# A change to a kernel

A Trainium2 kernel in raw Bass. Each change is traced through the code before it is run; then its result is given, and at the end why.

## The inputs

From the reference program:

~~~python
kernel_name = 'mk_macaron_d1_jaxref_r4_a3cb0b'
~~~

The reference program's inputs, by name, type and shape:

~~~text
L0_attn_x: float32 [2, 2048, 256]
L0_attn_Wq: float32 [256, 256]
L0_attn_bq: float32 [256]
L0_attn_Wk: float32 [256, 1024]
L0_attn_bk: float32 [1024]
L0_attn_Wv: float32 [256, 1024]
L0_attn_bv: float32 [1024]
L0_attn_Wo: float32 [1024, 256]
L0_attn_bo: float32 [256]
L0_attn_Wc: float32 [16, 64]
L0_ffn_W_r: float32 [256, 256]
L0_ffn_W_k: float32 [256, 256]
L0_ffn_W_v: float32 [256, 256]
L0_ffn_mu_r: float32 [256]
L0_ffn_mu_k: float32 [256]
~~~

## The kernel

This version passes the check below. Parts that the changes do not touch are left out, as marked.

~~~python
import concourse.bass as bass
# ... lines 2 to 9 stand in the diff
    BATCH = qk_scratch.shape[0]
    T = x.shape[0] // BATCH
    KT = C // P
    CH = 512
    NCH = T // CH
    BPC = CH // P
    NBLK = T // P
    HEADS, LAT = 16, 64
    HD = C // HEADS
    PAIRS = HEADS // 2
    PRODUCTS = ((0, 0), (0, 1), (0, 2), (1, 0), (1, 1), (2, 0))
    QROWS = len(PRODUCTS) * HD + 1
    SCALE = LAT ** -0.5
# ... lines 23 to 27 left out
    for c in range(NCH):
        UNITS += [(c, j, 0, False) for j in range(BPC * c)]
        UNITS += [(c, BPC * c + i, P * i, True) for i in range(BPC)]
    NU = len(UNITS)
# ... lines 32 to 34 left out
    NDIAG = NCH * BPC
    NP_BUF = 4
    PV_LAG = 3
    GROUPS = NCH // 2
    assert NU % NP_BUF == 0 and NU % 2 == 0
    ctx = ExitStack()
# ... lines 41 to 54 stand in the diff
        ones = sb("ones", [P, 32])
        head_rows = sb("head_rows", [P, KT, HEADS], bf16)
        eps_half = sb("eps_half", [P, BPC])
        tri = sb("tri", [P, P])
        x_sb = sb("x_sb", [P, NBLK, C])
        slots = sb("slots", [P, PAIRS, NBLK * P])
        stats = sb("stats", [P, 2, BPC, 6])
        mv = sb("mv", [P, 2, BPC, 2])
        rstd = sb("rstd", [P, 2, BPC])
        kmax4, kmax, over = sb("kmax4", [HEADS, NCH]), sb("kmax", [HEADS, 1]), sb("over", [HEADS, 1])
# ... lines 65 to 74 stand in the diff
            flat = t[:].rearrange("p a b -> p (a b)")[:, 2 * k:2 * (k + n)].bitcast(fp32)
            return flat.rearrange("p (a b) -> p a b", a=shape[0])
        W = CH * KT
        xn = [view(qs[0], i * W, W, (BPC, C)) for i in range(2)]
        x_r = [view(qs[1], i * W, W, (KT, CH)) for i in range(2)]
        x_k = [view(ks[0], i * W, W, (KT, CH)) for i in range(2)]
        diff = view(ks[1], 0, W, (KT, CH))
# ... lines 82 to 104 stand in the diff
        dve_step, waited = sem("dve_step"), sem("waited")
        stats_ready, rstd_ready, xn_ready = sem("stats_ready"), sem("rstd_ready"), sem("xn_ready")
        pool_step = sem("pool_step")
        xnt_made, xnt_copied = sem("xnt_made"), sem("xnt_copied")
        mixed = sem("mixed")
        gate_made, gate_ready = sem("gate_made"), sem("gate_ready")
        k_made, k_relu, kact_ready = sem("k_made"), sem("k_relu"), sem("kact_ready")
        ffn_made, ffn_read, ffn_added = sem("ffn_made"), sem("ffn_read"), sem("ffn_added")
        q_made, kp_made, v_made = sem("q_made"), sem("kp_made"), sem("v_made")
        q_copied, kp_copied, squares = sem("q_copied"), sem("kp_copied"), sem("squares")
        rounded = sem("rounded")
        v_stored, q_split, k_split = sem("v_stored"), sem("q_split"), sem("k_split")
        q_saved, k_saved = sem("q_saved"), sem("k_saved")
        norms_made, norms_read = sem("norms_made"), sem("norms_read")
        bound_inputs, bound_ready, shift_ready, shift_saved = (
            sem("bound_inputs"), sem("bound_ready"), sem("shift_ready"), sem("shift_saved"))
        over_ready, over_counted, flag_ready = sem("over_ready"), sem("over_counted"), sem("flag_ready")
        pair_loaded = [sem(f"pair_loaded{i}") for i in range(2)]
        ones_rows = sem("ones_rows")
        scored, exped, masked, summed, valued = sem("scored"), sem("exped"), sem("masked"), sem("summed"), sem("valued")
        y_copied, den_made, den_copied = sem("y_copied"), sem("den_made"), sem("den_copied")
        den_sent, den_back, rden_made, rden_sent, rden_back = (
            sem("den_sent"), sem("den_back"), sem("rden_made"), sem("rden_sent"), sem("rden_back"))
        y_scaled, bo_added, o_made, o_added = sem("y_scaled"), sem("bo_added"), sem("o_made"), sem("o_added")
        g_loaded, g_scored, g_read, g_max, g_sent, g_step = (
            sem("g_loaded"), sem("g_scored"), sem("g_read"), sem("g_max"), sem("g_sent"), sem("g_step"))
        LN_TURNS, FFN_TURNS = 3 * NCH, 2 * NCH
        V_TILES = NBLK * HEADS * LAT // CH
        def ln(b, st, c):
            return b * LN_TURNS + (st * NCH + c)
        def ff(b, w, c):
            return b * FFN_TURNS + (w * NCH + c)
        def the_pair_before(pp):
            return nc.s_assert_within(pp * 2 - 1, 0, PAIRS - 1,
                                      skip_runtime_bounds_check_because="the first turn is left out")
        def wait_alone(eng, s, count):
            eng.wait_ge(s, count)
            eng.sem_inc(waited, 1)
        G_TURNS, G_STEPS = 2 * NBLK, 4
        g_part = sb("g_part", [P, NCH + 1])
        g_diag = probs[0][:, 0, 0:P]
        g_top = sb("g_top", [P, 1])
        g_shift = sb("g_shift", [P, 2, NBLK], bf16)
        def g_turn(b, p, i):
            return (b * PAIRS + p) * G_TURNS + i
        O_BANKS = 6
# ... lines 151 to 153 left out
        def _(sp):
            for s, n in ((q_saved, 16), (k_saved, 16), (g_sent, 16), (den_sent, 48)):
                sp.sem_inc(s, n)
            def load_x0(c):
                rows = x[c * CH:(c + 1) * CH, :].rearrange("(n p) c -> p n c", p=P)
                sp.dma_start(x_sb[:, c * BPC:(c + 1) * BPC, :], rows).then_inc(x_loaded[c], 16)
            load_x0(0)
            sp.dma_start(wk_raw, wk_t).then_inc(wk_loaded, 16)
            sp.dma_start(b_k_raw[:], bk).then_inc(wk_loaded, 16)
            sp.wait_ge(wc_zeroed, 1)
            for i in range(2):
                sp.dma_start(wc_pair[i * LAT:(i + 1) * LAT, i * HD:(i + 1) * HD], wc_t).then_inc(wc_loaded, 16)
# ... lines 166 to 177 stand in the diff
            def load_pair(b, p, par):
                for s, (qp, kp) in enumerate(PRODUCTS):
                    rows = slice(s * HD, (s + 1) * HD)
                    sp.dma_start(qs[par][rows, :, :], part_rows(b, p, 0, qp)).then_inc(pair_loaded[par], 16)
                    sp.dma_start(ks[par][rows, :, :], part_rows(b, p, 1, kp)).then_inc(pair_loaded[par], 16)
                src = shift_scratch[b, bass.ds(p * 2, 2), :].rearrange("(o h) t -> o h t", o=1)
                sp.dma_start(qs[par][QROWS - 1:QROWS, :, :], src).then_inc(pair_loaded[par], 16)
                sp.dma_start(vb[par][:].rearrange("p a b -> p (a b)"),
                             slots[:, bass.ds(p, 1), :].rearrange("p o n -> p (o n)")).then_inc(pair_loaded[par], 16)
            def reciprocals(n):
                for g in range(GROUPS):
                    sp.wait_ge(den_copied, n * GROUPS + (2 + g + 1))
                    sp.dma_start(den_scratch[g], den[0:P:32, g, :]).then_inc(den_sent, 16)
                sp.wait_ge(den_sent, n * (16 * GROUPS) + (16 * GROUPS + 48))
                sp.dma_start(den_c[:], den_scratch.rearrange("g r (a c) -> (g r a) c", c=2 * T // P)).then_inc(den_back, 16)
                sp.wait_ge(rden_made, n + 1)
                sp.dma_start(rden_scratch.rearrange("g r (a c) -> (g r a) c", c=2 * T // P), rden_c[:]).then_inc(rden_sent, 16)
                sp.wait_ge(rden_sent, n * 16 + 16)
                sp.wait_ge(y_scaled, n + 1)
                for h in range(2):
                    src = rden_scratch.rearrange("g (c h) n -> h (g c) n", h=2)[h:h + 1]
                    sp.dma_start(rden[h * LAT:(h + 1) * LAT, :, :],
                                 src.to_broadcast([LAT, NCH, CH])).then_inc(rden_back, 16)
            def load_x(row, c):
                rows = x[bass.ds(row * T + c * CH, CH), :].rearrange("(n p) c -> p n c", p=P)
                sp.dma_start(x_sb[:, c * BPC:(c + 1) * BPC, :], rows).then_inc(x_loaded[c], 16)
            with sp.Fori(0, BATCH) as b:
                for c in range(NCH):
                    for what, parts, split, saved in ((0, q_parts, q_split, q_saved), (1, k_parts, k_split, k_saved)):
                        sp.wait_ge(split, b * NCH + (c + 1))
                        dst = qk_scratch[b, what, :, :, c * CH:(c + 1) * CH].rearrange("s (f p) t -> p (s f) t", p=P)
                        sp.dma_start(dst, parts.rearrange("p s f t -> p (s f) t")).then_inc(saved, 16)
                sp.wait_ge(shift_ready, b + 1)
                sp.dma_start(shift_scratch[b], shift).then_inc(shift_saved, 16)
# ... lines 212 to 216 left out
                general = sp.value_load(flag[0:1, 0:1], min_val=0, max_val=HEADS)
                with sp.If(general > 0):
                    with sp.Fori(0, PAIRS) as p:
                        for s, (qp, kp) in enumerate(PRODUCTS):
# ... lines 221 to 224 left out
                        dst = shift_scratch[b, bass.ds(p * 2, 2), :].rearrange("h (n p) -> p h n", p=P)
                        with nc.allow_non_contiguous_dma(reason="a column of maxima becomes a row"):
                            sp.dma_start(dst, g_shift[:]).then_inc(g_sent, 16)
                        wait_alone(sp, g_sent, (b * PAIRS + p) * 16 + 32)
                with sp.Else():
                    sp.sem_inc(g_loaded, PAIRS * len(PRODUCTS) * 32)
                    sp.sem_inc(g_sent, PAIRS * 16)
                wait_alone(sp, v_stored, b * V_TILES + V_TILES // 2)
# ... lines 233 to 238 stand in the diff
                        wait_alone(sp, valued, n * NU + (NU + NP_BUF))
                        with sp.If(pp < PAIRS // 2 - 1):
                            later = nc.s_assert_within(pp * 2 + (par + 2), 0, PAIRS - 1,
# ... lines 242 to 247 stand in the diff
                    sp.dma_start(rows, x_sb[:, c * BPC:(c + 1) * BPC, :]).then_inc(out_stored[c], 16)
                    wait_alone(sp, out_stored[c], b * 16 + 16)
                    with sp.If(b < BATCH - 1):
                        row = nc.s_assert_within(b + 1, 0, BATCH - 1,
# ... lines 252 to 257 stand in the diff
            def transposes(b, st, c):
                pe.wait_ge(xn_ready, ln(b, st, c) + 1)
                pe.wait_ge(xnt_copied, ln(b, st, c) + 1)
                for ft in range(KT):
                    for i in range(BPC):
                        last = nc.tensor.transpose(pa[:, ft, i * P:(i + 1) * P], xn[c % 2][:, i, ft * P:(ft + 1) * P],
                                                   ident[:])
                last.then_inc(xnt_made, 1)
            def ffn(b, w):
                for c in range(NCH):
                    if w == 1 and c == NCH - 1:
                        with pe.If(b < BATCH - 1):
# ... lines 270 to 272 left out
                    if w == 1 and c == 0:
                        pe.wait_ge(o_added, b * NBLK + NBLK)
                    for mt in range(KT):
                        for kt in range(KT):
                            last = mm(pb[:, mt, :], w_k[:, kt, mt * P:(mt + 1) * P], x_k[c % 2][:, kt, :],
                                      start=kt == 0, stop=kt == KT - 1)
                    last.then_inc(k_made, 1)
                    pe.wait_ge(gate_ready, ff(b, w, c) + 1)
                    for i in range(BPC):
                        for kt in range(KT):
                            last = mm(pc[:, i // 2, (i % 2) * C:(i % 2 + 1) * C], x_r[c % 2][:, kt, i * P:(i + 1) * P],
                                      w_r[:, kt, :], start=kt == 0, stop=kt == KT - 1)
                    last.then_inc(gate_made, 1)
# ... lines 286 to 289 left out
                    elif c == NCH - 1:
                        with pe.If(b < BATCH - 1):
# ... lines 292 to 294 left out
                    for i in range(BPC):
                        for kt in range(KT):
                            last = mm(pd[:, i // 2, (i % 2) * C:(i % 2 + 1) * C], kact[c % 2][:, kt, i * P:(i + 1) * P],
                                      w_v[:, kt, :], start=kt == 0, stop=kt == KT - 1)
                    last.then_inc(ffn_made, 1)
            def value_tile(b, half, c, i):
# ... lines 301 to 309 stand in the diff
                    turn = b * NCH + c
                    pe.wait_ge(xnt_copied, ln(b, 1, c) + 1 + 1)
                    if c == 0:
                        pe.wait_ge(k_relu, ff(b, 0, NCH - 1) + 1 + 1)
# ... lines 314 to 326 stand in the diff
                        for i in range(2):
                            value_tile(b, 0, c, 2 * what + i)
                    pe.wait_ge(squares, turn * 2 + 2)
                    for what in range(2):
                        for ft in range(KT):
                            last = mm(pb[0:HEADS, what, :], head_rows[:, ft, :], sq[what][:, ft, :],
                                      start=ft == 0, stop=ft == KT - 1)
                    last.then_inc(norms_made, 1)
                    if c + 2 < NCH:
                        transposes(b, 1, c + 2)
                for c in range(NCH):
                    for i in range(BPC):
                        value_tile(b, 1, c, i)
                    if c == 0:
                        pe.wait_ge(over_ready, b + 1)
                        wait_alone(pe, norms_read, (b + 1) * NCH)
                        mm(pb[0:1, 0, 0:1], over[:], ones[0:HEADS, 0:1], start=True, stop=True)\
                            .then_inc(over_counted, 1)
            def score(n, par, u):
                c, j, off, _ = UNITS[u]
                pe.wait_ge(exped, n * NU + (u + 1))
                for h in range(2):
                    last = mm(scores[u % 2][:, h, off:], ks[par][0:QROWS, h, j * P:(j + 1) * P],
                              qs[par][0:QROWS, h, c * CH + off:(c + 1) * CH], start=True, stop=True)
                last.then_inc(scored, 1)
            def value(n, par, u):
# ... lines 353 to 359 left out
                for h in range(2):
                    last = mm(pc[h * LAT:(h + 1) * LAT, c % 2, off:], vb[par][:, j, h * LAT:(h + 1) * LAT],
                              probs[u % NP_BUF][:, h, off:], start=u in FIRST, stop=u in LAST)
                last.then_inc(valued, 1)
            def denominators(n, g):
                last_unit = LAST[2 * g + 1]
                pe.wait_ge(summed, n * NU + (last_unit + NP_BUF + 1))
                pe.wait_ge(den_copied, n * GROUPS + (g + 1))
                for r in range(4):
                    last = mm(pd[32 * r:32 * (r + 1), g, :], ones[:], acc[2 * g + r // 2][:, r % 2, :],
                              start=True, stop=True)
                last.then_inc(den_made, 1)
            pe.wait_ge(ident_set, 1)
            pe.sem_inc(valued, NP_BUF)
            pe.sem_inc(den_made, GROUPS)
            pe.wait_ge(wk_loaded, 32)
            pe.wait_ge(wc_loaded, 32)
            for p in range(PAIRS):
                if p == PAIRS // 2:
                    transposes(0, 0, 0)
                for ct in range(KT):
                    mm(pc[:, ct, p * 2 * HD:(p + 1) * 2 * HD], wk_raw[:, p, ct * P:(ct + 1) * P], wc_pair[:],
                       start=True, stop=True)
            per = P // (2 * HD)
            for p in range(PAIRS):
                r = p % per
                last = mm(pb[32 * r:32 * (r + 1), 0, p // per:p // per + 1], wc_pair[:], b_k_raw[:, p:p + 1],
                          start=True, stop=True)
            last.then_inc(kc_done, 1)
# ... lines 389 to 398 stand in the diff
                with pe.If(general > 0):
                    with pe.Fori(0, PAIRS) as p:
                        loads = len(PRODUCTS) * 32
                        wait_alone(pe, g_loaded, (b * PAIRS + p) * loads + loads)
                        for i in range(G_TURNS):
                            h, blk = divmod(i, NBLK)
                            pe.wait_ge(g_read, g_turn(b, p, i) + 1)
                            for k in range(blk // BPC + 1):
                                width = min(CH, (blk + 1) * P - k * CH)
                                last = mm(banks[k][:, 0:width], qs[0][0:QROWS - 1, h, blk * P:(blk + 1) * P],
                                          ks[0][0:QROWS - 1, h, k * CH:k * CH + width], start=True, stop=True)
                            last.then_inc(g_scored, 1)
# ... lines 411 to 414 left out
                def arrived(n_half, par):
                    pe.wait_ge(pair_loaded[par], n_half * LOADS + LOADS)
# ... lines 417 to 419 left out
                with pe.Fori(0, PAIRS // 2) as pp:
                    n0 = b * PAIRS + pp * 2
                    for v in range(2 * NU - PV_LAG):
# ... lines 423 to 427 left out
                        if v == 5:
                            with pe.If(pp > 0):
                                denominators(n0 - 1, GROUPS - 1)
                        if v % NU == LAST[1] + 2:
                            denominators(n0 + v // NU, 0)
                        if v == NU + 5:
                            denominators(n0, GROUPS - 1)
# ... lines 435 to 437 left out
                            value(n0 + 1, 1, NU - PV_LAG + k)
                            score(n0 + 2, 0, k)
                    with pe.Else():
# ... lines 441 to 446 stand in the diff
                for first in range(0, NBLK, O_BANKS):
                    blks = range(first, min(first + O_BANKS, NBLK))
                    for p in range(PAIRS):
                        if first == 0:
                            pe.wait_ge(y_scaled, b * PAIRS + (p + 1) + 1)
                        for blk in blks:
                            if p == 0 and first > 0:
                                pe.wait_ge(o_added, b * NBLK + (blk - O_BANKS + 1))
                            last = mm(banks[2 + blk % O_BANKS][:, 0:C], slots[:, p, blk * P:(blk + 1) * P],
                                      w_o[:, p, :], start=p == 0, stop=p == PAIRS - 1)
                            if p == PAIRS - 1:
                                last.then_inc(o_made, 1)
# ... lines 459 to 461 left out
        @block.scalar
        def _(act):
            A = nc.scalar.activation
# ... lines 465 to 472 stand in the diff
                        with act.If(b < BATCH - 1):
                            copy_xnt(b + 1, 0, 0)
                    act.wait_ge(k_made, ff(b, w, c) + 1)
                    if c >= 2:
                        act.wait_ge(ffn_made, ff(b, w, c - 1))
                    A(kact[c % 2][:], pb[:], ACT.Relu).then_inc(k_relu, 1)
                    act.wait_ge(k_relu, ff(b, w, c) + 1 + 1)
                    A(kact[c % 2][:], kact[c % 2][:], ACT.Square).then_inc(kact_ready, 1)
# ... lines 481 to 483 left out
                    A(gate[c % 2].rearrange("p (a b) c -> p a (b c)", a=2), pc[:], ACT.Sigmoid).then_inc(gate_ready, 1)
# ... lines 485 to 491 left out
            def y_copy(n, p, c):
                act.wait_ge(valued, n * NU + (LAST[c] + NP_BUF + 1))
                dst = slots[:, bass.ds(p, 1), c * CH:(c + 1) * CH].rearrange("p o n -> p (o n)")
                A(dst, pc[:, c % 2, :], ACT.Copy).then_inc(y_copied, 1)
            def den_copy(n, g):
                act.wait_ge(den_made, n * GROUPS + (g + GROUPS + 1))
                act.wait_ge(den_sent, n * (16 * GROUPS) + 48)
                A(den[:, g, :], pd[:, g, :], ACT.Copy).then_inc(den_copied, 1)
            for s in (xnt_copied, gate_ready, k_relu):
# ... lines 501 to 504 left out
            copy_xnt(0, 0, 0)
            act.wait_ge(kc_done, 1)
            A(w_kc[:], pc[:, :, 0:C], ACT.Copy).then_inc(kc_copied, 1)
# ... lines 508 to 516 stand in the diff
                            (pb, qf, b_q, q_made, q_copied, q_parts, q_saved),
                            (pc, kf, b_kc, kp_made, kp_copied, k_parts, k_saved))):
                        act.wait_ge(made, turn + 1)
                        if c > 0:
                            act.wait_ge((q_split, k_split)[what], turn)
                        for mt in range(KT):
                            last = A(dst[:, mt, :], src[:, mt, :], ACT.Identity, bias=bias[:, mt:mt + 1])
                        last.then_inc(copied, 1)
# ... lines 525 to 528 left out
                        A(high[:, 0], dst, ACT.Copy).then_inc(rounded, 1)
# ... lines 530 to 533 left out
                    for what, (src, copied) in enumerate(((qf, q_copied), (kf, kp_copied))):
                        act.wait_ge(copied, turn + 1)
                        A(sq[what], src, ACT.Square).then_inc(squares, 1)
# ... lines 537 to 539 left out
                A(qnorm, qnorm, ACT.Sqrt, scale=kmax[:, 0:1]).then_inc(bound_ready, 1)
                with act.Fori(0, PAIRS // 2) as pp:
                    n0 = b * PAIRS + pp * 2
                    for s in range(2 * NU):
                        par, u = divmod(s, NU)
# ... lines 545 to 571 left out
        def _(pool):
# ... lines 573 to 586 left out
            g.affine_select(out=hr, in_=hr, compare_op=ALU.is_ge, fill=0.0, base=0,
                            pattern=[[P, KT], [-HD, HEADS]], channel_multiplier=1).then_inc(pool_step, 1)
            pool.wait_ge(pool_step, 5)
            g.affine_select(out=hr, in_=hr, compare_op=ALU.is_ge, fill=0.0, base=HD - 1,
                            pattern=[[-P, KT], [HD, HEADS]], channel_multiplier=-1).then_inc(consts_set, 1)
            def ln_power(b, st, c):
                turn = ln(b, st, c)
                wait_alone(pool, stats_ready, turn + 1)
                g.tensor_scalar(rstd[:, c % 2, :], mv[:, c % 2, :, 1], EPS, None, ALU.add).then_inc(pool_step, 1)
                pool.wait_ge(pool_step, turn + 6)
# ... lines 597 to 608 stand in the diff
                wait_alone(pool, q_saved, b * (16 * NCH) + 16 * NCH + 16)
                wait_alone(pool, bo_added, (b + 1) * NBLK)
                for i in range(2):
                    g.memset(ks[i][QROWS - 1:QROWS, :, :], 1.0).then_inc(ones_rows, 1)
                    wait_alone(pool, ones_rows, b * 2 + (i + 1))
                def scale_y(n, p):
                    pool.wait_ge(rden_back, n * 32 + 32)
                    pool.wait_ge(y_copied, n * NCH + (NCH + 2))
                    y = slots[:, bass.ds(p, 1), :].rearrange("p o n -> p (o n)")
                    g.tensor_tensor(y, y, rden[:].rearrange("p a b -> p (a b)"), ALU.mult).then_inc(y_scaled, 1)
                with pool.Fori(0, PAIRS // 2) as pp:
                    n0 = b * PAIRS + pp * 2
                    for par in range(2):
                        for u, (c, j, off, diag) in enumerate(UNITS):
                            if diag:
                                wait_alone(pool, exped, (n0 + par) * NU + (u + 3))
# ... lines 625 to 640 left out
        def _(dve):
            v = nc.vector
            count = [0]
            def link(b, ins, alone=False):
                count[0] += 1
                ins.then_inc(dve_step, 1)
                (wait_alone if alone else type(dve).wait_ge)(dve, dve_step, b * STEPS + count[0])
            def ln_stats(b, st, c, ahead=False):
# ... lines 649 to 652 left out
                else:
                    dve.wait_ge(o_added, b * NBLK + (c + 1) * BPC)
                for i in range(BPC):
                    last = v.bn_stats(stats[:, c % 2, i, :], x_sb[:, c * BPC + i, :])
                link(b - 1 if ahead else b, last, alone=True)
                for i in range(BPC):
                    last = v.bn_aggr(mv[:, c % 2, i, :], stats[:, c % 2, i, :])
                last.then_inc(stats_ready, 1)
            def ln_apply(b, st, c):
# ... lines 662 to 665 left out
                for i in range(BPC):
                    last = v.tensor_scalar(xn[c % 2][:, i, :], x_sb[:, c * BPC + i, :], mv[:, c % 2, i, 0:1],
                                           rstd[:, c % 2, i:i + 1], ALU.subtract, ALU.mult)
                last.then_inc(xn_ready, 1)
            def mix(b, w, c, ahead=False):
                cur, old = xnt[c % 2], xnt[(c + 1) % 2]
                now = b - 1 if ahead else b
                dve.wait_ge(xnt_copied, ln(b, 2 * w, c) + 1 + 1)
# ... lines 674 to 680 left out
                for dst, mu in ((x_r, mur), (x_k, muk)):
                    for kt in range(KT):
                        last = v.scalar_tensor_tensor(dst[c % 2][:, kt, :], diff[:, kt, :], mu[:, kt:kt + 1],
                                                      cur[:, kt, 0:CH], ALU.mult, ALU.add)
                last.then_inc(mixed, 1)
            def add_ffn(b, w, c):
# ... lines 687 to 694 left out
                ins = v.tensor_tensor(xc, xc, prod, ALU.add)
                ins.then_inc(ffn_added, 1)
            def normalise(b, st, c, ahead=False):
                ln_stats(b, st, c, ahead)
                ln_apply(b, st, c)
            def ffn(b, w):
                normalise(b, 2 * w, 2)
                for c in range(NCH):
# ... lines 703 to 707 left out
                        normalise(b, 1, c + 3 - NCH)
                    elif c >= 2:
                        with dve.If(b < BATCH - 1):
# ... lines 711 to 717 stand in the diff
                dst = slots[:, half * per:(half + 1) * per, blk * P:(blk + 1) * P]
                v.tensor_tensor(dst, pd[:, tile % 2, :].rearrange("p (a b) -> p a b", a=per),
                                b_val[:, half * CH:(half + 1) * CH].rearrange("p (a b) -> p a b", a=per),
                                ALU.add).then_inc(v_stored, 1)
            dve.sem_inc(summed, NP_BUF)
            for s in (ffn_read, mixed, g_read):
                dve.sem_inc(s, 1)
            normalise(0, 0, 0)
            normalise(0, 0, 1)
# ... lines 727 to 736 stand in the diff
                        normalise(b, 1, NCH - 1)
                    for what, (src, parts, split) in enumerate(((qf, q_parts, q_split), (kf, k_parts, k_split))):
                        dve.wait_ge(rounded, turn * 2 + (what + 1))
                        link(b, v.tensor_tensor(rest[what][:], src, parts[:, 0], ALU.subtract))
                        link(b, v.tensor_copy(parts[:, 1], rest[what][:]))
                        v.tensor_tensor(parts[:, 2], rest[what][:], parts[:, 1], ALU.subtract).then_inc(split, 1)
                        if what == 1:
                            dve.wait_ge(norms_made, turn + 1)
                            v.tensor_copy(qnorm[:, c * CH:(c + 1) * CH], pb[0:HEADS, 0, :])
# ... lines 746 to 751 stand in the diff
                    store_v(b, 1, 0, i)
                dve.wait_ge(bound_ready, b + 1)
                v.tensor_scalar(shift, qnorm, -MARGIN, None, ALU.mult).then_inc(shift_ready, 1)
                link(b, v.tensor_reduce(kmax4[:, 0:1], qnorm, AX.X, ALU.max))
                v.tensor_scalar(over[:], kmax4[:, 0:1], SAFE, None, ALU.is_gt).then_inc(over_ready, 1)
                for i in range(2, BPC):
                    store_v(b, 1, 0, i)
                dve.wait_ge(over_counted, b + 1)
                v.tensor_copy(flag[:], pb[0:1, 0, 0:1]).then_inc(flag_ready, 1)
                wait_alone(dve, flag_ready, b + 1)
                for c in range(1, NCH):
                    for i in range(BPC):
                        store_v(b, 1, c, i)
                general = dve.value_load(flag[0:1, 0:1], min_val=0, max_val=HEADS)
                with dve.If(general > 0):
                    with dve.Fori(0, PAIRS) as p:
                        wait_alone(dve, g_sent, (b * PAIRS + p) * 16 + 16)
                        for i in range(G_TURNS):
                            h, blk = divmod(i, NBLK)
                            k, low = blk // BPC, blk % BPC * P
                            turn = g_turn(b, p, i)
                            def g_link(ins, step):
                                ins.then_inc(g_step, 1)
# ... lines 775 to 784 left out
                            last = v.tensor_scalar(g_shift[:, h, blk:blk + 1], g_top[:], -1.0, None, ALU.mult)
                            last.then_inc(g_read, 1)
# ... lines 787 to 795 left out
                with dve.Fori(0, PAIRS // 2) as pp:
                    n0 = b * PAIRS + pp * 2
                    for par in range(2):
                        n = n0 + par
                        for u, (c, j, off, diag) in enumerate(UNITS):
# ... lines 801 to 804 left out
                            if u in FIRST:
                                dve.wait_ge(den_made, n * GROUPS + (c // 2 + 1))
                                v.tensor_copy(acc[c][:], probs[u % NP_BUF][:]).then_inc(summed, 1)
                            else:
                                dve.wait_ge(summed, n * NU + (u + NP_BUF))
                                a = acc[c][:, :, off:]
                                v.tensor_tensor(a, a, probs[u % NP_BUF][:, :, off:], ALU.add).then_inc(summed, 1)
# ... lines 812 to 818 left out
                dve.wait_ge(bo_added, (b + 1) * NBLK)
                for blk in range(NBLK):
                    dve.wait_ge(o_made, b * NBLK + (blk + 1))
# ... lines 822 to 831 left out
def _layout(inputs):
# ... lines 833 to 838 left out
    return {
# ... lines 840 to 842 left out
        "wq": rows(a["attn_Wq"]), "bq": cols(a["attn_bq"]),
        "wk_t": rows(a["attn_Wk"].T), "bk": cols(a["attn_bk"]), "wc_t": np.ascontiguousarray(a["attn_Wc"].T),
        "wv": rows(a["attn_Wv"]), "bv": a["attn_bv"].reshape(1, -1), "wo": rows(a["attn_Wo"]),
        "bo": a["attn_bo"].reshape(1, -1),
    }
def kernel(**inputs):
# ... lines 849 to 851 left out
    batch, t, c = inputs["L0_attn_x"].shape
    heads = 16
    arrays = {f"in_{k}": v for k, v in _layout(inputs).items()}
    nc = bacc.Bacc("TRN2", target_bir_lowering=False, num_devices=1)
    ins = [nc.dram_tensor(f"in_{k}", arrays[f"in_{k}"].shape, mybir.dt.from_np(arrays[f"in_{k}"].dtype),
# ... lines 857 to 865 stand in the diff
~~~

## The check

Each version is built for the chip and then run in the instruction-level simulator with its race detector on. The run must end, and the outputs must be finite and agree with the reference within bounds. A version can fail by a data race, a semaphore race, a deadlock, NaN or inf, wrong values, a read of memory that it has not written, or a refusal by the build. The simulator fills memory that was never written with NaN and refuses most reads of bytes that still belong to an earlier tile. The race detector takes semaphore waits and drains, with what follows from them, as order. Queue order serves between TensorE's matmuls and transposes, except in the row-tile case below; on another engine it does not order a compute instruction's write after an earlier compute instruction's read, whatever the distance. It also counts as data races, when nothing orders them, two engines on one PSUM bank and 32-partition quadrant, reads included; two matmuls from different row tiles of one tiling mode into one bank and quadrant; and two Pool instructions in which different Q7 cores both read or both write the same 16 partitions, the cores being counted from each operand's start partition. A wait on an engine's compute instruction covers its earlier compute instructions. Most reads of SBUF or PSUM bytes last written under another tensor's name are refused, padding included.

## Change 1, to the kernel above

~~~diff
--- before.py
+++ after.py
@@ -2,8 +2,8 @@
 from concourse import mybir
 from contextlib import ExitStack
 def macaron_block(nc, x, out, ffn_wr, ffn_wk, ffn_wv, mu_r, mu_k, wq, bq, wk_t, bk, wc_t, wv, bv, wo, bo,
-                  qk_scratch, shift_scratch, den_scratch, rden_scratch):
-    fp32, bf16, i32 = mybir.dt.float32, mybir.dt.bfloat16, mybir.dt.int32
+                  qk_scratch, wqk_low_scratch, wval_low_scratch, shift_scratch, den_scratch, rden_scratch):
+    fp32, f32r, bf16, i32 = mybir.dt.float32, mybir.dt.float32r, mybir.dt.bfloat16, mybir.dt.int32
     ALU, ACT, AX = mybir.AluOpType, mybir.ActivationFunctionType, mybir.AxisListType
     P = 128
     C = wq.shape[2]
@@ -41,14 +41,21 @@
     with ctx:
         def sb(name, shape, dt=fp32):
             return ctx.enter_context(nc.sbuf_tensor(name, shape, dt))
+        def region(name, size):
+            sb(name, [P, size // 4])
+            return nc.sbuf_base - size
+        def place(name, shape, dt, at):
+            return nc.alloc_sbuf_tensor_at(name, shape, dt, offset=at)
         def sem(name):
             return ctx.enter_context(nc.semaphore(name))
         w_r, w_k, w_v = sb("w_r", [P, KT, C]), sb("w_k", [P, KT, C]), sb("w_v", [P, KT, C])
         mur, muk = sb("mur", [P, KT]), sb("muk", [P, KT])
-        w_q, b_q = sb("w_q", [P, KT, C]), sb("b_q", [P, KT])
-        w_kc, b_kc = sb("w_kc", [P, KT, C]), sb("b_kc", [P, KT])
-        w_val, b_val = sb("w_val", [P, KT, HEADS * LAT]), sb("b_val", [P, HEADS * LAT])
-        w_o, b_o = sb("w_o", [P, PAIRS, C]), sb("b_o", [P, C])
+        w_q, b_q = sb("w_q", [P, KT, C], f32r), sb("b_q", [P, KT])
+        w_kc, b_kc = sb("w_kc", [P, KT, C], f32r), sb("b_kc", [P, KT])
+        w_val, b_val = sb("w_val", [P, KT, HEADS * LAT], f32r), sb("b_val", [P, HEADS * LAT])
+        wo_bytes = region("wo_bytes", 4 * PAIRS * C)
+        w_o, b_o = place("w_o", [P, PAIRS, C], fp32, wo_bytes), sb("b_o", [P, C])
+        w_val_low = place("w_val_low", [P, KT, HEADS * LAT], f32r, wo_bytes)
         b_k_raw = sb("b_k_raw", [P, PAIRS])
         wc_pair = sb("wc_pair", [P, 2 * HD])
         ident = sb("ident", [P, P])
@@ -65,10 +72,17 @@
         flag = sb("flag", [1, 1], i32)
         qs = [sb(f"qs{i}", [P, 2, T], bf16) for i in range(2)]
         ks = [sb(f"ks{i}", [P, 2, T], bf16) for i in range(2)]
-        vb = [sb(f"vb{i}", [P, NBLK, P]) for i in range(2)]
+        TILE = 4 * KT * CH
+        XNT = -(-4 * KT * (CH + 2) // 32) * 32
+        v_bytes = region("v_bytes", max(4 * 2 * NBLK * P, 2 * (XNT + TILE)))
+        vb = [place(f"vb{i}", [P, NBLK, P], fp32, v_bytes + i * 4 * NBLK * P) for i in range(2)]
         probs = [sb(f"probs{i}", [P, 2, CH]) for i in range(NP_BUF)]
-        acc = [sb(f"acc{i}", [P, 2, CH]) for i in range(NCH)]
-        den = sb("den", [P, GROUPS, CH])
+        acc_bytes = region("acc_bytes", NCH * 4 * 2 * CH)
+        acc = [place(f"acc{i}", [P, 2, CH], fp32, acc_bytes + i * 4 * 2 * CH) for i in range(NCH)]
+        den_bytes = region("den_bytes", 4 * GROUPS * CH)
+        den = place("den", [P, GROUPS, CH], fp32, den_bytes)
+        w_q_low = place("w_q_low", [P, KT, C], f32r, den_bytes)
+        w_kc_low = place("w_kc_low", [P, KT, C], f32r, den_bytes + 4 * KT * C)
         den_c, rden_c = sb("den_c", [P, 2 * T // P]), sb("rden_c", [P, 2 * T // P])
         rden = sb("rden", [P, NCH, CH])
         def view(t, k, n, shape):
@@ -82,23 +96,29 @@
         prod = view(ks[1], W, W, (BPC, C))
         kact = [probs[i] for i in range(2)]
         gate = [probs[2 + i][:].rearrange("p a (b c) -> p (a b) c", b=BPC // KT) for i in range(2)]
-        xnt = [vb[i][:].rearrange("p a b -> p (a b)")[:, 0:KT * (CH + 2)].rearrange("p (a b) -> p a b", a=KT)
-               for i in range(2)]
-        xt = [t[:] for t in acc]
+        xnt_at = [v_bytes + i * (XNT + TILE) for i in range(2)]
+        xnt = [place(f"xnt{i}", [P, KT, CH + 2], fp32, xnt_at[i])[:] for i in range(2)]
+        x_high = [place(f"x_high{i}", [P, KT, CH], f32r, acc_bytes + i * TILE) for i in range(NCH)]
+        x_low = [place(f"x_low{i}", [P, KT, CH], f32r, xnt_at[i % 2] + (XNT if i < 2 else 0)) for i in range(NCH)]
         qf, kf = view(qs[1], 0, W, (KT, CH)), view(qs[1], W, W, (KT, CH))
         q_parts = ks[0][:].rearrange("p a b -> p (a b)")[:, 0:3 * W].rearrange("p (s a b) -> p s a b", s=3, a=KT)
         k_parts = ks[1][:].rearrange("p a b -> p (a b)")[:, 0:3 * W].rearrange("p (s a b) -> p s a b", s=3, a=KT)
         rest = [probs[0], probs[1]]
-        sq = [probs[2 + i][:].rearrange("p a b -> p (a b)")[:, 0:W // 2].bitcast(bf16)
+        sq = [probs[2][:].rearrange("p a b -> p (a b)")[:, i * (W // 2):(i + 1) * (W // 2)].bitcast(bf16)
               .rearrange("p (a b) -> p a b", a=KT) for i in range(2)]
         qnorm = rden[0:HEADS].rearrange("p a b -> p (a b)")
-        shift = den[0:HEADS].rearrange("p a b -> p (a b)").bitcast(bf16)
-        wk_raw = slots[:].rearrange("p a b -> p (a b)")[:, 0:PAIRS * C].rearrange("p (a b) -> p a b", a=PAIRS)
+        shift = probs[3][0:HEADS].rearrange("p a b -> p (a b)").bitcast(bf16)
+        raw = slots[:].rearrange("p a b -> p (a b)")
+        wk_raw = raw[:, 0:PAIRS * C].rearrange("p (a b) -> p a b", a=PAIRS)
+        wv_raw = raw[:, NBLK * P:NBLK * P + KT * HEADS * LAT].rearrange("p (a b) -> p a b", a=KT)
+        wq_raw = raw[:, 2 * NBLK * P:2 * NBLK * P + KT * C].rearrange("p (a b) -> p a b", a=KT)
         pa, pb, pc, pd = (ctx.enter_context(nc.psum_tensor(n, [P, 2, CH], fp32)) for n in ("pa", "pb", "pc", "pd"))
         scores = [pa, pb]
         banks = [t[:, i, :] for t in (pa, pb, pc, pd) for i in range(2)]
         w_loaded, wc_zeroed, wc_loaded, wk_loaded = sem("w_loaded"), sem("wc_zeroed"), sem("wc_loaded"), sem("wk_loaded")
-        attn_w_loaded = sem("attn_w_loaded")
+        raw_w_loaded, bias_loaded, wo_loaded = sem("raw_w_loaded"), sem("bias_loaded"), sem("wo_loaded")
+        w_high, w_low, low_there = sem("w_high"), sem("w_low"), sem("low_there")
+        x_high_made = sem("x_high_made")
         consts_set, ident_set, kc_done, kc_copied = sem("consts_set"), sem("ident_set"), sem("kc_done"), sem("kc_copied")
         x_loaded = [sem(f"x_loaded{c}") for c in range(NCH)]
         out_stored = [sem(f"out_stored{c}") for c in range(NCH)]
@@ -166,12 +186,18 @@
             load_x0(1)
             for dst, src in ((mur, mu_r), (muk, mu_k), (w_k, ffn_wk), (w_r, ffn_wr), (w_v, ffn_wv)):
                 sp.dma_start(dst[:], src).then_inc(w_loaded, 16)
+            for dst, src in ((wq_raw, wq), (wv_raw, wv)):
+                sp.dma_start(dst, src).then_inc(raw_w_loaded, 16)
             for c in range(2, NCH):
                 load_x0(c)
-            for dst, src in ((w_q, wq), (b_q, bq), (w_val, wv), (w_o, wo)):
-                sp.dma_start(dst[:], src).then_inc(attn_w_loaded, 16)
-            sp.dma_start(b_val[:], bv.to_broadcast([P, HEADS * LAT])).then_inc(attn_w_loaded, 16)
-            sp.dma_start(b_o[:], bo.to_broadcast([P, C])).then_inc(attn_w_loaded, 16)
+            sp.dma_start(b_q[:], bq).then_inc(bias_loaded, 16)
+            sp.dma_start(b_val[:], bv.to_broadcast([P, HEADS * LAT])).then_inc(bias_loaded, 16)
+            sp.dma_start(b_o[:], bo.to_broadcast([P, C])).then_inc(bias_loaded, 16)
+            sp.wait_ge(w_low, 2)
+            sp.wait_ge(kc_copied, 3)
+            sp.dma_start(wval_low_scratch, w_val_low[:].bitcast(fp32)).then_inc(low_there, 16)
+            for i, low in enumerate((w_q_low, w_kc_low)):
+                sp.dma_start(wqk_low_scratch[i], low[:].bitcast(fp32)).then_inc(low_there, 16)
             def part_rows(b, p, what, part):
                 src = qk_scratch[b, what, part, bass.ds(p * (2 * HD), 2 * HD), :]
                 return src.rearrange("(h d) t -> d h t", h=2)
@@ -233,6 +259,8 @@
                 for par in range(2):
                     load_pair(b, par, par)
                 wait_alone(sp, v_stored, b * V_TILES + V_TILES)
+                wait_alone(sp, low_there, b * 48 + 48)
+                sp.dma_start(w_o[:], wo).then_inc(wo_loaded, 16)
                 with sp.Fori(0, PAIRS // 2) as pp:
                     for par in range(2):
                         n = b * PAIRS + pp * 2 + par
@@ -242,6 +270,10 @@
                                                        skip_runtime_bounds_check_because="the last turn is left out")
                             load_pair(b, later, par)
                         reciprocals(n)
+                for i, low in enumerate((w_q_low, w_kc_low)):
+                    sp.dma_start(low[:].bitcast(fp32), wqk_low_scratch[i]).then_inc(low_there, 16)
+                wait_alone(sp, o_made, b * NBLK + NBLK)
+                sp.dma_start(w_val_low[:].bitcast(fp32), wval_low_scratch).then_inc(low_there, 16)
                 for c in range(NCH):
                     sp.wait_ge(ffn_added, ff(b, 1, c) + 1)
                     rows = out[bass.ds(b * T + c * CH, CH), :].rearrange("(n p) c -> p n c", p=P)
@@ -252,6 +284,7 @@
                                                  skip_runtime_bounds_check_because="the last row is left out")
                         load_x(row, c)
             sp.wait_ge(rden_back, 32 * PAIRS * BATCH)
+            sp.wait_ge(low_there, 48 * (BATCH + 1))
         @block.tensor
         def _(pe):
             mm = nc.tensor.matmul
@@ -301,9 +334,11 @@
                 tile = half * NBLK + c * BPC + i
                 if tile >= 2:
                     pe.wait_ge(v_stored, b * V_TILES + (tile - 1))
-                for kt in range(KT):
-                    last = mm(pd[:, tile % 2, :], xt[c][:, kt, i * P:(i + 1) * P],
-                              w_val[:, kt, half * CH:(half + 1) * CH], start=kt == 0, stop=kt == KT - 1)
+                steps = [(kt, xs, ws) for kt in range(KT)
+                         for xs, ws in ((x_high, w_val), (x_high, w_val_low), (x_low, w_val))]
+                for k, (kt, xs, ws) in enumerate(steps):
+                    last = mm(pd[:, tile % 2, :], xs[c][:, kt, i * P:(i + 1) * P],
+                              ws[:, kt, half * CH:(half + 1) * CH], start=k == 0, stop=k == len(steps) - 1)
                 last.then_inc(v_made, 1)
             def projections(b):
                 for c in range(NCH):
@@ -314,13 +349,16 @@
                         pe.wait_ge(gate_ready, ff(b, 0, NCH - 1) + 1 + 1)
                     else:
                         pe.wait_ge(norms_read, turn)
-                    for what, (dst, wt, made) in enumerate(((pb, w_q, q_made), (pc, w_kc, kp_made))):
+                    for what, (dst, high, low, made) in enumerate(((pb, w_q, w_q_low, q_made),
+                                                                   (pc, w_kc, w_kc_low, kp_made))):
                         if dst is pc and c > 0:
                             pe.wait_ge(kp_copied, turn)
+                        steps = [(kt, ws, xs) for kt in range(KT)
+                                 for ws, xs in ((high, x_high), (high, x_low), (low, x_high))]
                         for mt in range(KT):
-                            for kt in range(KT):
-                                last = mm(dst[:, mt, :], wt[:, kt, mt * P:(mt + 1) * P], xt[c][:, kt, :],
-                                          start=kt == 0, stop=kt == KT - 1)
+                            for k, (kt, ws, xs) in enumerate(steps):
+                                last = mm(dst[:, mt, :], ws[:, kt, mt * P:(mt + 1) * P], xs[c][:, kt, :],
+                                          start=k == 0, stop=k == len(steps) - 1)
                         last.then_inc(made, 1)
                         if c == 0 and what == 0:
                             pe.wait_ge(ffn_read, ff(b, 0, NCH - 1) + 1 + 1)
@@ -389,10 +427,10 @@
             pe.wait_ge(w_loaded, 16 * 5)
             pe.wait_ge(consts_set, 3)
             transposes(0, 0, 1)
-            pe.wait_ge(kc_copied, 2)
+            pe.wait_ge(kc_copied, 3)
             with pe.Fori(0, BATCH) as b:
                 ffn(b, 0)
-                pe.wait_ge(attn_w_loaded, 16 * 6)
+                wait_alone(pe, low_there, b * 48 + 48)
                 projections(b)
                 wait_alone(pe, flag_ready, b + 1)
                 general = pe.value_load(flag[0:1, 0:1], min_val=0, max_val=HEADS)
@@ -441,6 +479,7 @@
                         for k in range(PV_LAG):
                             value(n0 + 1, 1, NU - PV_LAG + k)
                 denominators(b * PAIRS + (PAIRS - 1), GROUPS - 1)
+                pe.wait_ge(wo_loaded, b * 16 + 16)
                 wait_alone(pe, exped, (b + 1) * (PAIRS * NU) + 2)
                 wait_alone(pe, y_copied, (b + 1) * (PAIRS * NCH) + 2)
                 wait_alone(pe, den_copied, (b + 1) * (PAIRS * GROUPS) + 2)
@@ -465,8 +504,10 @@
             def copy_xnt(b, st, c):
                 act.wait_ge(xnt_made, ln(b, st, c) + 1)
                 act.wait_ge(mixed, ff(b, st // 2, c) + 1 if st != 1 else ff(b, 1, 0) + 1)
-                dst = xt[c] if st == 1 else xnt[c % 2][:, :, 1:CH + 1]
-                A(dst, pa[:], ACT.Copy).then_inc(xnt_copied, 1)
+                if st == 1:
+                    A(x_high[c][:], pa[:], ACT.Copy).then_inc(x_high_made, 1)
+                else:
+                    A(xnt[c % 2][:, :, 1:CH + 1], pa[:], ACT.Copy).then_inc(xnt_copied, 1)
             def ffn(b, w):
                 for c in range(NCH):
                     if w == 1 and c == NCH - 1:
@@ -508,9 +549,12 @@
             A(b_kc[:], pb[:, 0, 0:KT], ACT.Copy).then_inc(kc_copied, 1)
             act.wait_ge(kc_copied, 2)
             copy_xnt(0, 0, 1)
+            act.wait_ge(raw_w_loaded, 32)
+            A(w_q[:], wq_raw, ACT.Copy).then_inc(w_high, 1)
+            A(w_val[:], wv_raw, ACT.Copy).then_inc(w_high, 1)
             with act.Fori(0, BATCH) as b:
                 ffn(b, 0)
-                act.wait_ge(attn_w_loaded, 16 * 6)
+                act.wait_ge(bias_loaded, 16 * 3)
                 for c in range(NCH):
                     turn = b * NCH + c
                     for what, (src, dst, bias, made, copied, high, saved) in enumerate((
@@ -597,12 +641,15 @@
                 g.tensor_tensor(rstd[:, c % 2, :], rstd[:, c % 2, :], eps_half[:], ALU.pow).then_inc(rstd_ready, 1)
             for c in range(2):
                 ln_power(0, 0, c)
+            pool.wait_ge(w_high, 2)
+            for low, whole, high in ((w_q_low, wq_raw, w_q), (w_val_low, wv_raw, w_val)):
+                g.tensor_tensor(low[:], whole, high[:].bitcast(fp32), ALU.subtract).then_inc(w_low, 1)
             with pool.Fori(0, BATCH) as b:
                 for st in range(2):
                     for c in range(2 if st == 0 else 0, NCH):
                         ln_power(b, st, c)
                 pool.wait_ge(xn_ready, ln(b, 1, NCH - 1) + 1)
-                pool.wait_ge(attn_w_loaded, 16 * 6)
+                pool.wait_ge(bias_loaded, 16 * 3)
                 for i in range(NBLK):
                     g.tensor_tensor(x_sb[:, i, :], x_sb[:, i, :], b_o[:], ALU.add).then_inc(bo_added, 1)
                 wait_alone(pool, k_saved, b * (16 * NCH) + 16 * NCH + 16)
@@ -711,7 +758,12 @@
                             normalise(b + 1, 0, c - 2, ahead=True)
                             if c == NCH - 1:
                                 mix(b + 1, 0, 0, ahead=True)
+                    if w == 0 and c >= 2:
+                        lower(b, c - 2)
                     add_ffn(b, w, c)
+            def lower(b, c):
+                dve.wait_ge(x_high_made, b * NCH + (c + 1))
+                v.tensor_tensor(x_low[c][:], pa[:], x_high[c][:].bitcast(fp32), ALU.subtract).then_inc(xnt_copied, 1)
             def store_v(b, half, c, i):
                 tile, blk, per = half * NBLK + c * BPC + i, c * BPC + i, PAIRS // 2
                 dve.wait_ge(v_made, b * V_TILES + (tile + 1))
@@ -727,10 +779,12 @@
             dve.wait_ge(w_loaded, 16 * 5)
             dve.wait_ge(consts_set, 3)
             mix(0, 0, 0)
+            dve.wait_ge(kc_copied, 2)
+            v.tensor_tensor(w_kc_low[:], pc[:, :, 0:C], w_kc[:].bitcast(fp32), ALU.subtract).then_inc(kc_copied, 1)
             lead = count[0]
             with dve.Fori(0, BATCH) as b:
                 ffn(b, 0)
-                dve.wait_ge(attn_w_loaded, 16 * 6)
+                dve.wait_ge(bias_loaded, 16 * 3)
                 for c in range(NCH):
                     turn = b * NCH + c
                     if c == 0:
@@ -746,6 +800,8 @@
                             v.tensor_reduce(kmax4[:, c:c + 1], pb[0:HEADS, 1, :], AX.X, ALU.max).then_inc(norms_read, 1)
                         for i in range(2):
                             store_v(b, 0, c, 2 * what + i)
+                    if c + 2 < NCH:
+                        lower(b, c + 2)
                 dve.wait_ge(norms_read, (b + 1) * NCH)
                 v.tensor_reduce(kmax[:], kmax4[:], AX.X, ALU.max).then_inc(bound_inputs, 1)
                 for i in range(2):
@@ -857,9 +913,11 @@
                           kind="ExternalInput").ap() for k in _IN]
     out = nc.dram_tensor("out", (batch * t, c), mybir.dt.float32, kind="ExternalOutput").ap()
     qk = nc.dram_tensor("qk_scratch", (batch, 2, 3, c, t), mybir.dt.bfloat16, kind="Internal").ap()
+    wqk_low = nc.dram_tensor("wqk_low_scratch", (2, 128, c // 128, c), mybir.dt.float32, kind="Internal").ap()
+    wval_low = nc.dram_tensor("wval_low_scratch", (128, c // 128, heads * 64), mybir.dt.float32, kind="Internal").ap()
     shift = nc.dram_tensor("shift_scratch", (batch, heads, t), mybir.dt.bfloat16, kind="Internal").ap()
     den = nc.dram_tensor("den_scratch", (2, 4, 512), mybir.dt.float32, kind="Internal").ap()
     rden = nc.dram_tensor("rden_scratch", (2, 4, 512), mybir.dt.float32, kind="Internal").ap()
-    macaron_block(nc, ins[0], out, *ins[1:], qk, shift, den, rden)
+    macaron_block(nc, ins[0], out, *ins[1:], qk, wqk_low, wval_low, shift, den, rden)
     r = run_bass_kernel_spmd(nc, [arrays], core_ids=[0])
     return np.asarray(r.results[0]["out"]).reshape(batch, t, c)
~~~

### Trace

1. The diff in order.
 - Two new DRAM scratch arguments, and the dtype name `f32r`.
 - `region`/`place` helpers. `w_q`, `w_kc`, `w_val` become f32r; `w_val_low` shares bytes with `w_o`.
 - `vb` is placed in `v_bytes`, `acc` in `acc_bytes`, and `den` shares with `w_q_low`/`w_kc_low`.
 - `xnt`, `x_high`, `x_low` are placed; `sq` moves into `probs[2]`, `shift` into `probs[3]`; raw weights go to `slots`.
 - Semaphores: `attn_w_loaded` is split; `w_high`, `w_low`, `low_there`, `x_high_made` are new.
 - SP: raw loads, low parts saved, then reloaded per row; `w_o` loaded per row.
 - PE: three products per step in `value_tile` and `projections`, plus waits.
 - ACT: the st 1 copy goes to `x_high`; weights are rounded. Pool: `w_q_low`, `w_val_low`. DVE: `lower`, `w_kc_low`.

2. Shapes. `GROUPS = NCH // 2` with two-group scratch of [2,4,512] gives NCH = 4, T = 2048, NBLK = 16, BPC = 4. `gate` and `prod` need KT = 2, so C = 256 and HD = 16. W = 1024, TILE = 4096, XNT = 4*2*514 = 4112 rounded to 4128. `v_bytes` is max(16384, 2*8224) = 16448 bytes, 64 more than before. `acc_bytes` is 16384, and `den_bytes` is 4096 = 2048 + 2048 for the two low weights. `w_val_low` is 8192 bytes, equal to `w_o`. All placements fit, and growth is small.

3. Do the raw weights overlap in `slots`? `wk_raw` is floats 0..2047, `wv_raw` 2048..4095, `wq_raw` 4096..4607: disjoint. `store_v` later writes there, after `v_made`. PE reached those tiles after `low_there >= 48`, which SP starts after `w_low >= 2`, so ACT and Pool have read them. Closed.

4. Does the prologue hang? SP waits for `w_low` 2 and `kc_copied` 3, after issuing all x, weight and bias loads. ACT makes `kc_copied` 1 and 2, copies xnt 1 (needing `mixed` 2 from `mix(0,0,0)`), then waits `raw_w_loaded` 32, already issued. DVE makes `kc_copied` 3 after seeing 2. Pool follows `w_high` 2. No cycle. DVE reads `pc` after ACT's copy of it, and PE waits for 3 before writing `pc` again.

5. Are `x_high` and `x_low` counted correctly? `xnt_copied` now comes from ACT for st 0 and 2, and from DVE for st 1. At b = 0, `transposes(0,1,0)` waits 5, met by the initial 1 and four ACT copies. `transposes(0,1,1)` waits 6, met by `lower(0,0)`. DVE increments only after `x_high_made`, which ACT makes after its st 0 copies. For `pa`, DVE reads after ACT through `x_high_made`, and PE overwrites only after `lower`. One PSUM input per DVE instruction is legal by the Trainium skill's PSUM page. Closed.

6. Does `lower(b, 2)` overwrite `xnt0` while it is read? Its x_low[2] starts at `v_bytes + 0`. It waits for `x_high_made` b*4+3, and ACT's copy waited for `mixed` at b*8+5, the initial one plus all four mixes of w = 0. That covers the mix reads. Closed.

7. Is `shift` in `probs[3]` safe? 2048 bf16 is 4096 bytes, an exact fit. The exp into `probs[3]` needs a score, the score needs `pair_loaded`, and that pair includes the shift row from DRAM. The wait on `shift_saved` falls in left-out lines; it is not decided here.

8. Low weights in `den`. ACT writes `den` after `den_made`, hence after PE's projections. The reload follows `reciprocals(n)`, which waits `den_copied` and all `den_sent`. `w_val_low` reloads after `o_made` b*16+16. `low_there` reaches 96 before PE's projections at b = 1. Closed.

9. Who else writes the bytes of `x_low`, and when? With offsets from `v_bytes`: x_low[0] is 4128..8223, x_low[1] is 8224+4128 = 12352..16447, x_low[2] is 0..4095, x_low[3] is 8224..12319. `vb[0]` is 0..8191 and `vb[1]` is 8192..16383. So `vb` overlaps all four.

10. Who reads `x_low` last? `value_tile` uses steps `(x_low, w_val)` for both halves. `projections` runs half 0 inside the c loop, tiles 0..15, then `for c in range(NCH): for i in range(BPC): value_tile(b, 1, c, i)`, tiles 16..31. The last read of x_low[3] is tile 31, and x_low[2] is read through tile 27.

11. When does SP write `vb`? The sequence is `wait_alone(sp, v_stored, b * V_TILES + V_TILES // 2)`, then `for par in range(2): load_pair(b, par, par)`, and only then `wait_alone(sp, v_stored, b * V_TILES + V_TILES)`. V_TILES = 16*16*64/512 = 32, so at b = 0 the first wait is met at 16, when half 0 is stored. `load_pair` ends with a DMA into `vb[par]` from `slots` pair 0 or 1, pairs that half 0 fills, and has no wait of its own.

12. Does another visible wait hold SP? SP reads `flag`, made after `over_counted`, which PE issues after tiles 16..19. That leaves tiles 20..31 to run. Tile 24 reads x_low[2] at 0..4095 and tile 28 reads x_low[3] at 8224..12319; nothing shown makes the `vb` DMAs wait for them. Tile 20 reads x_low[1] at 12352 and beyond, inside `vb[1]`. Before the change these tiles read `xt` in `acc`, outside `vb`, so the half-way wait sufficed. The left-out lines 212-216 stand before the flag read; a full wait there would make the `V_TILES // 2` wait pointless. The Trainium skill's DMA page gives the completion semaphore as the ordering available, and here SP issues without waiting for the reader.

13. The `w_o` load stands after the full `v_stored` wait, so `w_val_low` is guarded; `vb` against `x_low` is not.

14. Weighing. The unordered pair is DMA write of `vb[0]`/`vb[1]` against PE reads of `x_low[1..3]` in tiles 20 to 31, present in each row on any schedule. Should the DMA land first, the reads would also meet bytes written under the name `vb`, a refused read, but that depends on timing while the missing order does not. The forecast is a data race on the SBUF bytes of `v_bytes`.

Verdict before the run: it fails with a data race (chance of passing: 5 in 100).

### Result

The version failed with a data race.

~~~text
RaceCondition: Single-core race (core 0)
WRITE(vb0_51) without proper synchronization with prior op READ(x_low2_68) which is PE instruction #428, but this WRITE is only synchronized with PE instructions through #401. The current op is SDMA packets on HWDGE queue of SP (qSPDynamicHW) engines 0,1,2,3,4,5,6,7,8,9,10,11,12,13,14,15 (#43 on engine 0).
Prior Instruction I-1282 :  PE Matmult out=[dt.float32@pd_set:[[1024, 128], [1, 512]]] in=[dt.float32r@w_val_set+512:[[2048, 128], [1, 512]], dt.float32r@x_low2_68_set:[[1024, 128], [1, 128]]] start_tensor_calc=False stop_tensor_calc=False tile_size=(128, 128) tile_position=(0, 0) 
Current Instruction I-313 :  SP DMACopy out=[dt.float32@vb0_51_set:[[2048, 128], [1, 2048]]] in=[dt.float32@slots_set:[[16384, 128], [1, 2048]]] queue=qSPDynamicHW mode=Copy oob_is_err=True cce_op=AluOpType.bypass single_packet=False ant_dge_precooked=False  update:S[pair_loaded0]+=16
~~~

## Trying a fix

Steps 11 and 12 found it: I-313 writes `vb0_51` while I-1282, PE #428, reads `x_low2_68` with `w_val_set+512`, half 1; SP's order reaches only PE #401. The `vb` loads need the full `v_stored` count, which the next wait already has.

~~~diff
--- before.py
+++ after.py
@@ -256,8 +256,7 @@
                     sp.sem_inc(g_loaded, PAIRS * len(PRODUCTS) * 32)
                     sp.sem_inc(g_sent, PAIRS * 16)
-                wait_alone(sp, v_stored, b * V_TILES + V_TILES // 2)
+                wait_alone(sp, v_stored, b * V_TILES + V_TILES)
                 for par in range(2):
                     load_pair(b, par, par)
-                wait_alone(sp, v_stored, b * V_TILES + V_TILES)
                 wait_alone(sp, low_there, b * 48 + 48)
                 sp.dma_start(w_o[:], wo).then_inc(wo_loaded, 16)
~~~

The count b * V_TILES + V_TILES follows tile 31 through `v_made` and `store_v`, so both `vb` writes come after every read of `x_low`. No visible tile needs a loaded pair, and SP already waited for this count before its next loop, so no new cycle appears. No space changes. The remaining risk is a second fault in a later row, in the shared bytes of `xnt` and `vb` or in the `shift` row, where left-out lines decide. Chance of passing: 77 in 100.

The patched version passed the check.

The run confirms that the full `v_stored` count closes the reported race and that SP does not deadlock; it was not run on a chip. The patch cures the fault but adds more order than needed: the `qs` and `ks` loads lose their overlap with half 1. "The `vb` loads need the full `v_stored` count" is false for `vb[0]`, whose overlapping bytes are last read in tile 27, 28 stores into the row; `vb[1]` needs tile 31.

## Why change 1 failed

The deciding rule, from the race detector's order and the code's waits, is that a DMA must be ordered, by waits or drains and what follows from them, after the last compute instruction that reads the old contents of the bytes it writes. Before the change, value tiles read `xt` in `acc`, apart from `vb`, so the half-way wait was enough. The Trainium skill's overview says engines are unsynchronised and unsynced access is a real hazard, so a chip could read value data as `x_low`.

The trace in hindsight. Steps 9 to 12 decided it, and their byte ranges and tile numbers hold when recounted. The message settles the main finding; the pairs with `vb[1]` are likely but not named. Step 7 rested on left-out lines for `shift_saved`, and step 12 argued around left-out lines 212-216; the result confirms that no sufficient wait stands there. Step 14 says "in each row", which is too wide: in a row with `general > 0`, SP sends `g_shift`, which DVE makes after it has stored every tile, so a wait in left-out lines 221-224 likely orders the `vb` loads there. The simulator pass of the patched version reports no fault in the `shift`, `den` or prologue paths, which it keeps.

To carry over. When a buffer is moved into bytes that a later DMA or instruction writes, list its last reader in every loop that uses it, and check that the waits before that write place it after that reader, directly or through other waits, rather than only after the point that sufficed for the old placement.
